# A change to a kernel

A Trainium2 kernel in Tile for eight cores. Each change is traced through the code before it is run; then its result is given, and at the end why.

## The inputs

From the reference program:

~~~python
kernel_name = 'mk_adj_ffn_d1_adj_r2_56a2d4'
~~~

The reference program's inputs, by name, type and shape, before any split over the cores:

~~~text
x: bfloat16 [8, 1024, 128]
adj: bfloat16 [8, 1024, 1024]
nodemask: bfloat16 [8, 1024]
L0_gnn_weight: bfloat16 [5, 128, 128]
L0_gnn_w_ih: bfloat16 [384, 128]
L0_gnn_w_hh: bfloat16 [384, 128]
L0_gnn_b_ih: bfloat16 [384]
L0_gnn_b_hh: bfloat16 [384]
L0_ffn_Wr: bfloat16 [128, 8]
L0_ffn_br: bfloat16 [8]
L0_ffn_W1: bfloat16 [8, 128, 256]
L0_ffn_b1: bfloat16 [8, 256]
L0_ffn_W2: bfloat16 [8, 256, 128]
L0_ffn_b2: bfloat16 [8, 128]
L0_ffn_gamma: bfloat16 [128]
L0_ffn_beta: bfloat16 [128]
~~~

## The kernel

This version passes the check below. Lines that stand in the diff are not repeated here, as marked.

~~~python
import math
from concourse import bass, mybir
from concourse.masks import make_identity
# ... lines 4 to 20 stand in the diff
        "x": (shard, None, None),
# ... lines 22 to 332 stand in the diff
~~~

## The check

Each version is built for the chip and then run in the instruction-level simulator with its race detector on. The run must end, and the outputs must be finite and agree with the reference within bounds. A version can fail by a data race, a semaphore race, a deadlock, NaN or inf, wrong values, a read of memory that it has not written, or a refusal by the build. The simulator fills memory that was never written with NaN and refuses most reads of bytes that still belong to an earlier tile. Tile gives a tile its slot at its first write; tiles of one tag take their slots in the order in which the code first writes them, while other ready work may be reordered; a deadlock over slots is found when the kernel is built.

## Change 1, to the kernel above

~~~diff
--- before.py
+++ after.py
@@ -4,17 +4,20 @@
 ACT = mybir.ActivationFunctionType
 ALU = mybir.AluOpType
 AX = mybir.AxisListType
+ENG = mybir.EngineType
 BF = mybir.dt.bfloat16
 F32 = mybir.dt.float32
 U32 = mybir.dt.uint32
-PSUM = bass.MemoryType.PSUM
 P = 128
 N = 1024
 NB = 8
+NC = 4
+CW = 256
 E = 8
 L = 5
 CORES = [list(range(8))]
 LN_EPS = 1e-5
+EXP_LN_SET = "natural_log_exp_and_others"
 def input_shard_spec():
     shard = ("core_a", "core_b", "hbm")
     return {
@@ -22,311 +25,341 @@
         "adj": (shard, None, None),
         "nodemask": (shard, None),
     }
-def rstd_of(nc, pool, var, n, neghalf, name):
-    ve = pool.tile([P, n], F32, name=name + "_ve")
-    rs = pool.tile([P, n], F32, name=name + "_rs")
-    nc.vector.tensor_scalar(ve[:], var, LN_EPS, None, op0=ALU.add)
-    nc.gpsimd.tensor_tensor(rs[:], ve[:], neghalf[:, :n], op=ALU.pow)
-    return rs
 def kernel(tc, ins, outs):
     nc = tc.nc
     out = outs[0]
     mm = nc.tensor.matmul
+    V = nc.vector
+    S = nc.scalar
+    G = nc.gpsimd
     with (
         tc.sbuf_pool(name="const", bufs=1) as const,
         tc.sbuf_pool(name="work", bufs=2) as work,
+        tc.psum_pool(name="psum", bufs=1) as psum,
     ):
+        def ps(tag, shape, dt=F32):
+            bufs = {"A": 2, "G": 4, "M": 2}[tag]
+            return psum.tile(shape, dt, name="ps" + tag, tag=tag, bufs=bufs)
+        S.preload_act_table_set(EXP_LN_SET)
         xs = const.tile([P, NB, P], BF, name="xs")
-        nc.sync.dma_start(xs[:], ins["x"][0].rearrange("(p b) d -> p b d", b=NB))
-        adj = const.tile([P, NB, N], BF, name="adj")
+        nc.sync.dma_start(xs[:], ins["x"][0].rearrange("(b p) d -> p b d", p=P))
+        wg = const.tile([P, L, P], BF, name="wg")
+        S.dma_start(wg[:], ins["L0_gnn_weight"].rearrange("l d e -> d l e"))
+        adj = [const.tile([P, 2, N], BF, name=f"adj{q}") for q in range(4)]
         adj_src = ins["adj"][0].rearrange("(b p) j -> p b j", p=P)
+        nc.sync.dma_start(adj[0][:], adj_src[:, 0:2, :])
+        nc.sync.dma_start(adj[1][:], adj_src[:, 2:4, :])
         wih = const.tile([P, 3, P], BF, name="wih")
         whh = const.tile([P, 3, P], BF, name="whh")
-        nc.scalar.dma_start(wih[:], ins["L0_gnn_w_ih"].rearrange("(g c) d -> c g d", c=P))
-        nc.scalar.dma_start(whh[:], ins["L0_gnn_w_hh"].rearrange("(g c) d -> c g d", c=P))
-        bias_rows = const.tile([6, P], BF, name="bias_rows")
-        nc.scalar.dma_start(bias_rows[0:3, :], ins["L0_gnn_b_ih"].rearrange("(g c) -> g c", c=P))
-        nc.scalar.dma_start(bias_rows[3:6, :], ins["L0_gnn_b_hh"].rearrange("(g c) -> g c", c=P))
-        wg = const.tile([P, L, P], BF, name="wg")
-        nc.scalar.dma_start(wg[:], ins["L0_gnn_weight"].rearrange("l d e -> d l e"))
-        for b in range(NB):
-            nc.sync.dma_start(adj[:, b, :], adj_src[:, b, :])
-        mask = const.tile([P, NB], BF, name="mask")
-        nc.scalar.dma_start(mask[:], ins["nodemask"][0].rearrange("(p b) -> p b", b=NB))
-        wr = const.tile([P, E], BF, name="wr")
-        nc.scalar.dma_start(wr[:], ins["L0_ffn_Wr"][:, :])
-        rows = const.tile([1, 2 * P + E], BF, name="rows")
-        nc.scalar.dma_start(rows[:, 0:P], ins["L0_ffn_gamma"][:].unsqueeze(0))
-        nc.scalar.dma_start(rows[:, P : 2 * P], ins["L0_ffn_beta"][:].unsqueeze(0))
-        nc.scalar.dma_start(rows[:, 2 * P :], ins["L0_ffn_br"][:].unsqueeze(0))
-        b1r = const.tile([E, 2, P], BF, name="b1r")
-        nc.scalar.dma_start(b1r[:], ins["L0_ffn_b1"].rearrange("e (g f) -> e g f", f=P))
-        b2r = const.tile([E, P], BF, name="b2r")
-        nc.scalar.dma_start(b2r[:], ins["L0_ffn_b2"][:, :])
+        S.dma_start(wih[:], ins["L0_gnn_w_ih"].rearrange("(g c) d -> c g d", c=P))
+        nc.sync.dma_start(adj[2][:], adj_src[:, 4:6, :])
+        S.dma_start(whh[:], ins["L0_gnn_w_hh"].rearrange("(g c) d -> c g d", c=P))
+        nc.sync.dma_start(adj[3][:], adj_src[:, 6:8, :])
         w1 = const.tile([P, E, 2 * P], BF, name="w1")
         nc.sync.dma_start(w1[:], ins["L0_ffn_W1"].rearrange("e d f -> d e f"))
         w2 = const.tile([P, E, 2, P], BF, name="w2")
         nc.sync.dma_start(w2[:], ins["L0_ffn_W2"].rearrange("e (g f) d -> f e g d", f=P))
+        maskT = const.tile([P, N], BF, name="maskT")
+        nc.sync.dma_start(maskT[:], ins["nodemask"][:, :].broadcast_to([P, N]))
         ident = const.tile([P, P], BF, name="ident")
         make_identity(nc, ident[:])
-        identf = const.tile([P, P], F32, name="identf")
-        make_identity(nc, identf[:])
+        mean_w = const.tile([P, P], BF, name="mean_w")
+        V.memset(mean_w[:], 1.0 / P)
+        eps = const.tile([P, 1], F32, name="eps")
+        V.memset(eps[:], LN_EPS)
         ones_row = const.tile([1, P], BF, name="ones_row")
-        nc.vector.memset(ones_row[:], 1.0)
-        neghalf = const.tile([P, NB], F32, name="neghalf")
-        nc.gpsimd.memset(neghalf[:], -0.5)
+        V.memset(ones_row[:], 1.0)
+        bias_rows = const.tile([6, P], BF, name="bias_rows")
+        G.dma_start(bias_rows[0:3, :], ins["L0_gnn_b_ih"].rearrange("(g c) -> g c", c=P))
+        G.dma_start(bias_rows[3:6, :], ins["L0_gnn_b_hh"].rearrange("(g c) -> g c", c=P))
+        rows = const.tile([1, 2 * P + E], BF, name="rows")
+        G.dma_start(rows[:, 0:P], ins["L0_ffn_gamma"][:].unsqueeze(0))
+        G.dma_start(rows[:, P : 2 * P], ins["L0_ffn_beta"][:].unsqueeze(0))
+        G.dma_start(rows[:, 2 * P :], ins["L0_ffn_br"][:].unsqueeze(0))
+        b1r = const.tile([E, 2, P], BF, name="b1r")
+        G.dma_start(b1r[:], ins["L0_ffn_b1"].rearrange("e (g f) -> e g f", f=P))
+        b2r = const.tile([E, P], BF, name="b2r")
+        G.dma_start(b2r[:], ins["L0_ffn_b2"][:, :])
+        wr = const.tile([P, E], BF, name="wr")
+        G.dma_start(wr[:], ins["L0_ffn_Wr"][:, :])
+        neghalf = const.tile([P, 4], F32, name="neghalf")
+        G.memset(neghalf[:], -0.5)
         econst = const.tile([P, E], F32, name="econst")
-        nc.gpsimd.memset(econst[:], math.e)
+        G.memset(econst[:], math.e)
+        ones8 = const.tile([E, P], BF, name="ones8")
+        G.memset(ones8[:], 1.0)
+        def layernorm_T(src, dst, accum=None):
+            pmean = ps("M", [P, CW])
+            mm(pmean[:], lhsT=mean_w[:], rhs=src, start=True, stop=True)
+            xc = work.tile([P, CW], BF, name="xc", bufs=3)
+            V.tensor_tensor(xc[:], src, pmean[:], op=ALU.subtract)
+            sq = work.tile([P, CW], BF, name="sq", bufs=3)
+            V.tensor_tensor(sq[:], xc[:], xc[:], op=ALU.mult)
+            pvar = ps("M", [P, CW])
+            mm(pvar[:], lhsT=mean_w[:], rhs=sq[:], start=True, stop=True)
+            ln = work.tile([P, CW], F32, name="ln", bufs=3)
+            S.activation(ln[:], pvar[:], ACT.Ln, bias=eps[:])
+            rs = work.tile([P, CW], F32, name="rs", bufs=3)
+            S.activation(rs[:], ln[:], ACT.Exp, scale=-0.5)
+            if accum is None:
+                V.tensor_tensor(dst, xc[:], rs[:], op=ALU.mult)
+            else:
+                V.scalar_tensor_tensor(dst, xc[:], 1.0, rs[:], op0=ALU.mult, op1=ALU.mult, accum_out=accum)
+        xT = [const.tile([P, CW], BF, name=f"xT{c}") for c in range(NC)]
+        hT = [work.tile([P, CW], BF, name=f"hT{c}") for c in range(NC)]
+        for c in range(NC):
+            px = ps("G", [P, 2, P], BF)
+            for k in range(2):
+                nc.tensor.transpose(px[:, k, :], xs[:, 2 * c + k, :], ident[:])
+            V.tensor_copy(xT[c][:], px[:].rearrange("p k q -> p (k q)"))
+            layernorm_T(xT[c][:], hT[c][:])
+        S.preload_act_table(ACT.Sigmoid)
         wihT = const.tile([P, 3, P], BF, name="wihT")
         whhT = const.tile([P, 3, P], BF, name="whhT")
-        bias = const.tile([P, 6], F32, name="bias")
+        for src, dst in ((wih, wihT), (whh, whhT)):
+            pt = ps("G", [P, 3, P], BF)
+            for g in range(3):
+                nc.tensor.transpose(pt[:, g, :], src[:, g, :], ident[:])
+            S.copy(dst[:], pt[:])
+        pb = ps("G", [P, 24])
+        mm(pb[:, 0:6], lhsT=bias_rows[:], rhs=ident[0:6, 0:6], start=True, stop=True)
+        for g in range(2):
+            mm(pb[:, 8 + 8 * g : 16 + 8 * g], lhsT=b1r[:, g, :], rhs=ident[0:E, 0:E], start=True, stop=True)
+        bias = const.tile([P, 24], F32, name="bias")
+        V.tensor_copy(bias[:], pb[:])
         brz = const.tile([P, 2], F32, name="brz")
-        b1T = const.tile([P, 2, E], F32, name="b1T")
-        gb = const.tile([P, 2 * P + E], F32, name="gb")
-        hT = const.tile([P, N], BF, name="hT0")
-        with tc.psum_pool(name="ps0", bufs=1) as ps0:
-            pt = ps0.tile([P, 6, P], BF, name="pt")
-            for g in range(3):
-                nc.tensor.transpose(pt[:, g, :], wih[:, g, :], ident[:])
-                nc.tensor.transpose(pt[:, 3 + g, :], whh[:, g, :], ident[:])
-            nc.vector.tensor_copy(wihT[:], pt[:, 0:3, :])
-            nc.vector.tensor_copy(whhT[:], pt[:, 3:6, :])
-            pb = ps0.tile([P, 32], F32, name="pb")
-            mm(pb[:, 0:6], lhsT=bias_rows[:], rhs=ident[0:6, 0:6], start=True, stop=True)
-            for g in range(2):
-                mm(pb[:, 8 + 8 * g : 16 + 8 * g], lhsT=b1r[:, g, :], rhs=ident[0:E, 0:E], start=True, stop=True)
-            nc.vector.tensor_copy(bias[:], pb[:, 0:6])
-            nc.vector.tensor_tensor(brz[:], bias[:, 0:2], bias[:, 3:5], op=ALU.add)
-            nc.vector.tensor_copy(b1T[:], pb[:, 8:24].rearrange("p (g e) -> p g e", e=E))
-            pg = ps0.tile([P, 2 * P + E], F32, name="pg")
-            mm(pg[:], lhsT=ones_row[:], rhs=rows[:], start=True, stop=True)
-            nc.scalar.copy(gb[:], pg[:])
-            st = work.tile([P, NB, 6], F32, name="st")
-            mv = work.tile([P, NB, 2], F32, name="mv")
-            for b in range(NB):
-                nc.vector.bn_stats(st[:, b, :], xs[:, b, :])
-                nc.vector.bn_aggr(mv[:, b, :], st[:, b, :])
-            rs = rstd_of(nc, work, mv[:, :, 1], NB, neghalf, "ln1")
-            xn = const.tile([P, NB, P], BF, name="xn")
-            for b in range(NB):
-                nc.vector.tensor_scalar(
-                    xn[:, b, :], xs[:, b, :], mv[:, b, 0:1], rs[:, b : b + 1], op0=ALU.subtract, op1=ALU.mult
+        V.tensor_tensor(brz[:], bias[:, 0:2], bias[:, 3:5], op=ALU.add)
+        b1T = bias[:, 8:24].rearrange("p (g e) -> p g e", e=E)
+        pg = ps("G", [P, 2 * P])
+        mm(pg[:], lhsT=ones_row[:], rhs=rows[:, 0 : 2 * P], start=True, stop=True)
+        gb = const.tile([P, 2 * P], BF, name="gb")
+        S.copy(gb[:], pg[:])
+        wrf = const.tile([P, E], F32, name="wrf")
+        V.tensor_scalar(wrf[:], wr[:], 1.0 / N, None, op0=ALU.mult)
+        amat = [const.tile([P, 2, N], BF, name=f"amat{q}") for q in range(4)]
+        for q in range(4):
+            V.tensor_scalar(amat[q][:], adj[q][:], 0.0, None, op0=ALU.not_equal)
+        x1T = [const.tile([P, CW], BF, name=f"x1T{c}") for c in range(NC)]
+        def message(l, c, h):
+            pm = ps("M", [P, 2, P])
+            for k in range(2):
+                mm(pm[:, k, :], lhsT=h[c][:, k * P : (k + 1) * P], rhs=wg[:, l, :], start=True, stop=True)
+            ms = work.tile([P, 2, P], BF, name=f"ms{c}")
+            if c % 2 == 0:
+                V.tensor_copy(ms[:], pm[:])
+            else:
+                S.copy(ms[:], pm[:])
+            return ms
+        def aggregate(pa, j, c, ms):
+            for k in range(2):
+                mm(
+                    pa[j][:], lhsT=ms[:, k, :], rhs=amat[c][:, k, j * 512 : (j + 1) * 512],
+                    start=(c == 0 and k == 0), stop=(c == NC - 1 and k == 1),
                 )
-            hv = hT[:].rearrange("d (p b) -> d p b", b=NB)
-            for g in range(2):
-                px = ps0.tile([P, 4, P], BF, name=f"px{g}")
-                for k in range(4):
-                    nc.tensor.transpose(px[:, k, :], xn[:, 4 * g + k, :], ident[:])
-                nc.scalar.copy(hv[:, :, 4 * g : 4 * g + 4], px[:].rearrange("d b p -> d p b"))
-        amat = const.tile([P, NB, N], BF, name="amat")
-        for b in range(NB):
-            nc.vector.tensor_scalar(amat[:, b, :], adj[:, b, :], 0.0, None, op0=ALU.not_equal)
-        with tc.psum_pool(name="psg", bufs=1) as psg:
-            for l in range(L):
-                ms = work.tile([P, NB, P], BF, name="ms")
-                for g in range(2):
-                    pm = psg.tile([P, 4, P], F32, name=f"pm{g}")
-                    for k in range(4):
-                        b = 4 * g + k
-                        mm(pm[:, k, :], lhsT=hT[:, b * P : (b + 1) * P], rhs=wg[:, l, :], start=True, stop=True)
-                    nc.vector.tensor_copy(ms[:, 4 * g : 4 * g + 4, :], pm[:])
-                pa = [psg.tile([P, 512], F32, name=f"pa{j}") for j in range(2)]
-                for g in range(2):
-                    for j in range(2):
-                        for k in range(4):
-                            b = 4 * g + k
-                            mm(
-                                pa[j][:], lhsT=ms[:, b, :], rhs=amat[:, b, j * 512 : (j + 1) * 512],
-                                start=(b == 0), stop=(b == NB - 1),
-                            )
-                hn_new = work.tile([P, N], BF, name="hT")
-                for j in range(2):
-                    js = slice(j * 512, (j + 1) * 512)
-                    ag = work.tile([P, 512], BF, name=f"ag{j}")
-                    nc.scalar.copy(ag[:], pa[j][:])
-                    pr = psg.tile([P, 512], F32, name="pr")
-                    pz = psg.tile([P, 512], F32, name="pz")
-                    pi = psg.tile([P, 512], F32, name="pi")
-                    ph = psg.tile([P, 512], F32, name="ph")
-                    mm(pr[:], lhsT=whhT[:, 0, :], rhs=hT[:, js], start=True, stop=False)
-                    mm(pz[:], lhsT=whhT[:, 1, :], rhs=hT[:, js], start=True, stop=False)
-                    mm(ph[:], lhsT=whhT[:, 2, :], rhs=hT[:, js], start=True, stop=True)
-                    mm(pr[:], lhsT=wihT[:, 0, :], rhs=ag[:], start=False, stop=True)
-                    mm(pz[:], lhsT=wihT[:, 1, :], rhs=ag[:], start=False, stop=True)
-                    mm(pi[:], lhsT=wihT[:, 2, :], rhs=ag[:], start=True, stop=True)
-                    r = work.tile([P, 512], BF, name=f"r{j}")
-                    z = work.tile([P, 512], BF, name=f"z{j}")
-                    nc.scalar.activation(r[:], pr[:], ACT.Sigmoid, bias=brz[:, 0:1])
-                    nc.scalar.activation(z[:], pz[:], ACT.Sigmoid, bias=brz[:, 1:2])
-                    t = work.tile([P, 512], BF, name=f"t{j}")
-                    nc.vector.scalar_tensor_tensor(t[:], ph[:], bias[:, 5:6], r[:], op0=ALU.add, op1=ALU.mult)
-                    t2 = work.tile([P, 512], BF, name=f"t2{j}")
-                    nc.vector.tensor_tensor(t2[:], pi[:], t[:], op=ALU.add)
-                    nn = work.tile([P, 512], BF, name=f"nn{j}")
-                    nc.scalar.activation(nn[:], t2[:], ACT.Tanh, bias=bias[:, 2:3])
-                    zh = work.tile([P, 512], BF, name=f"zh{j}")
-                    nc.gpsimd.tensor_tensor(zh[:], z[:], hT[:, js], op=ALU.mult)
-                    zc = work.tile([P, 512], BF, name=f"zc{j}")
-                    nc.vector.tensor_scalar(zc[:], z[:], -1.0, 1.0, op0=ALU.mult, op1=ALU.add)
-                    v = work.tile([P, 512], BF, name=f"v{j}")
-                    nc.vector.tensor_tensor(v[:], zc[:], nn[:], op=ALU.mult)
-                    nc.vector.tensor_tensor(hn_new[:, js], v[:], zh[:], op=ALU.add)
-                hT = hn_new
-        x1 = const.tile([P, NB, P], F32, name="x1")
-        xn2 = const.tile([P, NB, P], BF, name="xn2")
-        xn2T = const.tile([P, NB, P], BF, name="xn2T")
-        hsum = work.tile([P, 2], F32, name="hsum")
-        with tc.psum_pool(name="ps1", bufs=1) as ps1:
-            hb = hT[:].rearrange("d (p b) -> d b p", b=NB)
-            maskf = work.tile([P, NB], F32, name="maskf")
-            nc.vector.tensor_copy(maskf[:], mask[:])
-            st2 = work.tile([P, NB, 6], F32, name="st2")
-            mv2 = work.tile([P, NB, 2], F32, name="mv2")
-            for g in range(2):
-                px = ps1.tile([P, 4, P], BF, name=f"ph{g}")
-                for k in range(4):
-                    b = 4 * g + k
-                    nc.tensor.transpose(px[:, k, :], hb[:, b, :], ident[:])
-                    nc.vector.scalar_tensor_tensor(
-                        x1[:, b, :], px[:, k, :], maskf[:, b : b + 1], xs[:, b, :], op0=ALU.mult, op1=ALU.add
+        def gate_h(c, h):
+            prz = ps("G", [P, 2, CW])
+            pih = ps("G", [P, 2, CW])
+            mm(prz[:, 0, :], lhsT=whhT[:, 0, :], rhs=h[c][:], start=True, stop=False, skip_group_check=True)
+            mm(prz[:, 1, :], lhsT=whhT[:, 1, :], rhs=h[c][:], start=False, stop=False, skip_group_check=True)
+            mm(pih[:, 1, :], lhsT=whhT[:, 2, :], rhs=h[c][:], start=True, stop=True, skip_group_check=True)
+            return prz, pih
+        def gate_i(prz, pih, ag):
+            mm(prz[:, 0, :], lhsT=wihT[:, 0, :], rhs=ag, start=False, stop=False, skip_group_check=True)
+            mm(prz[:, 1, :], lhsT=wihT[:, 1, :], rhs=ag, start=False, stop=True, skip_group_check=True)
+            mm(pih[:, 0, :], lhsT=wihT[:, 2, :], rhs=ag, start=False, stop=True, skip_group_check=True)
+        def update(l, c, prz, pih, h):
+            r = work.tile([P, CW], BF, name=f"r{c}")
+            z = work.tile([P, CW], BF, name=f"z{c}")
+            S.activation(r[:], prz[:, 0, :], ACT.Sigmoid, bias=brz[:, 0:1])
+            S.activation(z[:], prz[:, 1, :], ACT.Sigmoid, bias=brz[:, 1:2])
+            t = work.tile([P, CW], BF, name=f"t{c}")
+            V.scalar_tensor_tensor(t[:], pih[:, 1, :], bias[:, 5:6], r[:], op0=ALU.add, op1=ALU.mult)
+            t2 = work.tile([P, CW], BF, name=f"t2{c}")
+            V.tensor_tensor(t2[:], pih[:, 0, :], t[:], op=ALU.add)
+            nn = work.tile([P, CW], BF, name=f"nn{c}")
+            S.activation(nn[:], t2[:], ACT.Tanh, bias=bias[:, 2:3])
+            zh = work.tile([P, CW], BF, name=f"zh{c}")
+            G.tensor_tensor(zh[:], z[:], h[c][:], op=ALU.mult)
+            zc = work.tile([P, CW], BF, name=f"zc{c}")
+            V.tensor_scalar(zc[:], z[:], -1.0, 1.0, op0=ALU.mult, op1=ALU.add)
+            if l == L - 1:
+                cs = slice(c * CW, (c + 1) * CW)
+                zcm = work.tile([P, CW], BF, name=f"zcm{c}")
+                V.tensor_tensor(zcm[:], zc[:], maskT[:, cs], op=ALU.mult)
+                zhm = work.tile([P, CW], BF, name=f"zhm{c}")
+                G.tensor_tensor(zhm[:], zh[:], maskT[:, cs], op=ALU.mult)
+                zhx = work.tile([P, CW], BF, name=f"zhx{c}")
+                G.tensor_tensor(zhx[:], zhm[:], xT[c][:], op=ALU.add)
+                zc, zh, dst = zcm, zhx, x1T[c]
+            else:
+                dst = work.tile([P, CW], BF, name=f"hT{c}")
+            v = work.tile([P, CW], BF, name=f"v{c}")
+            V.tensor_tensor(v[:], zc[:], nn[:], op=ALU.mult)
+            V.tensor_tensor(dst[:], v[:], zh[:], op=ALU.add)
+            return dst
+        for l in range(L):
+            pa = [ps("A", [P, 512]) for j in range(2)]
+            ms = [None] * NC
+            for c in range(2):
+                ms[c] = message(l, c, hT)
+                aggregate(pa, 0, c, ms[c])
+                aggregate(pa, 1, c, ms[c])
+            for c in range(2, 4):
+                ms[c] = message(l, c, hT)
+                aggregate(pa, 0, c, ms[c])
+            new = [None] * NC
+            for j in range(2):
+                cc = (2 * j, 2 * j + 1)
+                gates = [gate_h(c, hT) for c in cc]
+                ag = []
+                for i, c in enumerate(cc):
+                    a = work.tile([P, CW], BF, name=f"ag{c}")
+                    if i == 0:
+                        S.copy(a[:], pa[j][:, 0:CW])
+                    else:
+                        V.tensor_copy(a[:], pa[j][:, CW:])
+                    ag.append(a)
+                for i, c in enumerate(cc):
+                    gate_i(*gates[i], ag[i][:])
+                if j == 0:
+                    aggregate(pa, 1, 2, ms[2])
+                    aggregate(pa, 1, 3, ms[3])
+                for i, c in enumerate(cc):
+                    new[c] = update(l, c, *gates[i], hT)
+            hT = new
+        S.preload_act_table_set(EXP_LN_SET)
+        xn2T = [const.tile([P, 512], BF, name=f"xn2T{q}") for q in range(2)]
+        hsum = const.tile([P, NC], F32, name="hsum")
+        for c in range(NC):
+            layernorm_T(x1T[c][:], xn2T[c // 2][:, (c % 2) * CW : (c % 2 + 1) * CW], accum=hsum[:, c : c + 1])
+        hs = work.tile([P, 1], F32, name="hs")
+        V.tensor_reduce(hs[:], hsum[:], axis=AX.X, op=ALU.add)
+        pl = ps("M", [P, E])
+        mm(pl[:], lhsT=ones_row[:], rhs=rows[:, 2 * P :], start=True, stop=False)
+        mm(pl[:], lhsT=hs[:].broadcast_to([P, P]), rhs=wrf[:], start=False, stop=True)
+        nmx = work.tile([P, 1], F32, name="nmx")
+        V.tensor_reduce(nmx[:], pl[:], axis=AX.X, op=ALU.max, negate=True)
+        ex = work.tile([P, E], F32, name="ex")
+        sm = work.tile([P, 1], F32, name="sm")
+        S.activation(ex[:], pl[:], ACT.Exp, bias=nmx[:], accum_out=sm[:])
+        ri = work.tile([P, 1], F32, name="ri")
+        V.reciprocal(ri[:], sm[:])
+        rw = work.tile([P, E], F32, name="rw")
+        V.tensor_scalar(rw[:], ex[:], ri[:], None, op0=ALU.mult)
+        S.preload_act_table(ACT.Gelu)
+        rwall = work.tile([P, 8, E], F32, name="rwall")
+        with tc.collective(replica_groups=CORES, shared_outs=[rwall[:]], sems=1) as cc:
+            inc = cc.remote_dma_broadcast_einops(rwall[:], rw[:], remote_sem=cc.sems[0], repeat="R p f -> S p R f")
+            cc.wait_inc(cc.sems[0], inc, acquire=[rwall[:]])
+        x1b = const.tile([P, 2, 4, P], BF, name="x1b")
+        x1v = [t[:].rearrange("d (p b) -> d b p", b=4) for t in x1T]
+        for q in range(2):
+            px = ps("G", [P, 4, P], BF)
+            for b in range(4):
+                for k in range(2):
+                    nc.tensor.transpose(px[64 * k : 64 * k + 64, b, :], x1v[2 * q + k][:, b, :], ident[:])
+            V.tensor_tensor(
+                x1b[:, q], px[:], gb[:, P:].unsqueeze(1).broadcast_to([P, 4, P]), op=ALU.add
+            )
+        load = work.tile([P, E], F32, name="load")
+        V.tensor_reduce(load[:], rwall[:].rearrange("p r e -> p e r"), axis=AX.X, op=ALU.add)
+        cap = float(math.ceil(8 * N * 1.25 / E))
+        sc = work.tile([P, E], F32, name="sc")
+        V.reciprocal(sc[:], load[:])
+        V.tensor_scalar(sc[:], sc[:], cap / N, 1.0, op0=ALU.mult, op1=ALU.min)
+        ss = work.tile([P, E], F32, name="ss")
+        V.tensor_tensor(ss[:], rw[:], sc[:], op=ALU.mult)
+        top = work.tile([P, 8], F32, name="top")
+        V.max(top[:], ss[:])
+        idx = work.tile([P, 8], U32, name="idx")
+        V.max_index(idx[:], top[:], ss[:])
+        sh = work.tile([P, E], F32, name="sh")
+        V.tensor_scalar(sh[:], top[:], top[:, 0:1], None, op0=ALU.subtract)
+        ex2 = work.tile([P, E], F32, name="ex2")
+        G.tensor_tensor(ex2[:], econst[:], sh[:], op=ALU.pow)
+        sm2 = work.tile([P, 1], F32, name="sm2")
+        V.tensor_reduce(sm2[:], ex2[:], axis=AX.X, op=ALU.add)
+        ri2 = work.tile([P, 1], F32, name="ri2")
+        V.reciprocal(ri2[:], sm2[:])
+        df = work.tile([P, 1], F32, name="df")
+        V.tensor_tensor(df[:], ex2[:, 0:1], ex2[:, 1:2], op=ALU.subtract)
+        th = work.tile([P, 1], F32, name="th")
+        ri2h = work.tile([P, 1], F32, name="ri2h")
+        V.tensor_scalar(ri2h[:], ri2[:], 0.5, None, op0=ALU.mult)
+        S.activation(th[:], df[:], ACT.Tanh, scale=ri2h[:])
+        tw = work.tile([P, 2], F32, name="tw")
+        V.tensor_scalar(tw[:, 0:1], th[:], 0.5, 0.5, op0=ALU.mult, op1=ALU.add)
+        V.tensor_scalar(tw[:, 1:2], th[:], -0.5, 0.5, op0=ALU.mult, op1=ALU.add)
+        wd = work.tile([P, E], F32, name="wd")
+        wd1 = work.tile([P, E], F32, name="wd1")
+        V.tensor_scalar(wd1[:], ss[:], top[:, 0:1], tw[:, 0:1], op0=ALU.is_equal, op1=ALU.mult)
+        V.tensor_scalar(wd[:], ss[:], top[:, 1:2], tw[:, 1:2], op0=ALU.is_equal, op1=ALU.mult)
+        V.tensor_tensor(wd[:], wd[:], wd1[:], op=ALU.add)
+        wdd = work.tile([E, E], F32, name="wdd")
+        V.tensor_tensor(wdd[:], wd[0:E, :], ident[0:E, 0:E], op=ALU.mult)
+        wcol = work.tile([E, 1], F32, name="wcol")
+        V.tensor_reduce(wcol[:], wdd[:], axis=AX.X, op=ALU.add)
+        b2w = work.tile([E, P], BF, name="b2w")
+        V.tensor_scalar(b2w[:], b2r[:], wcol[:], None, op0=ALU.mult)
+        e_pe = []
+        b1s = []
+        w2s = []
+        for k in range(2):
+            e_pe.append(nc.tensor.value_load(idx[0:1, k : k + 1], min_val=0, max_val=E - 1))
+            e_dv = V.value_load(idx[0:1, k : k + 1], min_val=0, max_val=E - 1)
+            bk = work.tile([P, 2], F32, name=f"b1s{k}")
+            V.tensor_copy(bk[:].unsqueeze(2), b1T[:, :, bass.ds(e_dv, 1)])
+            b1s.append(bk)
+            wk = work.tile([P, 2, P], BF, name=f"w2s{k}")
+            V.tensor_scalar(
+                wk[:].unsqueeze(1), w2[:, bass.ds(e_dv, 1), :, :], tw[:, k : k + 1], None, op0=ALU.mult
+            )
+            w2s.append(wk)
+        every = [const.tile([P, 8, 512], BF, name=f"every{q}") for q in range(2)]
+        out_v = out.rearrange("r (q p b) d -> q p r (b d)", q=2, b=4)
+        hids = []
+        for q in range(2):
+            hid = const.tile([P, 4, 512], BF, name=f"hid{q}")
+            for k in range(2):
+                for f in range(2):
+                    pf = ps("G", [P, 512])
+                    mm(
+                        pf[:],
+                        lhsT=w1[:, bass.ds(e_pe[k], 1), f * P : (f + 1) * P].rearrange("p o f -> p (o f)"),
+                        rhs=xn2T[q][:], start=True, stop=True,
                     )
-                    nc.vector.bn_stats(st2[:, b, :], x1[:, b, :])
-                    nc.vector.bn_aggr(mv2[:, b, :], st2[:, b, :])
-            rs2 = rstd_of(nc, work, mv2[:, :, 1], NB, neghalf, "ln2")
-            for g in range(2):
-                pxt = ps1.tile([P, 4, P], BF, name=f"pxt{g}")
-                for k in range(4):
-                    b = 4 * g + k
-                    nc.vector.tensor_scalar(
-                        xn2[:, b, :], x1[:, b, :], mv2[:, b, 0:1], rs2[:, b : b + 1],
-                        op0=ALU.subtract, op1=ALU.mult,
-                    )
-                    nc.tensor.transpose(pxt[:, k, :], xn2[:, b, :], ident[:])
-                nc.scalar.activation(
-                    xn2T[:, 4 * g : 4 * g + 4, :], pxt[:], ACT.Copy, accum_out=hsum[:, g : g + 1]
+                    S.activation(hid[:, 2 * k + f, :], pf[:], ACT.Gelu, bias=b1s[k][:, f : f + 1])
+            hids.append(hid)
+        for q in range(2):
+            hv = hids[q][:].rearrange("f n (p b) -> f n b p", b=4)
+            xv = xn2T[q][:].rearrange("d (p b) -> d b p", b=4)
+            py = ps("A", [P, 4, P])
+            st = work.tile([P, 4, 6], F32, name="st")
+            mv = work.tile([P, 4, 2], F32, name="mv")
+            for b in range(4):
+                mm(py[:, b, :], lhsT=xv[:, b, :], rhs=ident[:], start=True, stop=False)
+                mm(py[:, b, :], lhsT=ones8[:], rhs=b2w[:], start=False, stop=False)
+                for n in range(4):
+                    mm(py[:, b, :], lhsT=hv[:, n, b, :], rhs=w2s[n // 2][:, n % 2, :], start=False, stop=(n == 3))
+                V.bn_stats(st[:, b, :], py[:, b, :])
+                V.bn_aggr(mv[:, b, :], st[:, b, :])
+            ve = work.tile([P, 4], F32, name="ve")
+            V.tensor_scalar(ve[:], mv[:, :, 1], LN_EPS, None, op0=ALU.add)
+            rs = work.tile([P, 4], F32, name="rs3")
+            G.tensor_tensor(rs[:], ve[:], neghalf[:], op=ALU.pow)
+            yn = work.tile([P, 4, P], BF, name="yn")
+            for b in range(4):
+                V.tensor_scalar(
+                    yn[:, b, :], py[:, b, :], mv[:, b, 0:1], rs[:, b : b + 1], op0=ALU.subtract, op1=ALU.mult
                 )
-            x1b = const.tile([P, NB, P], F32, name="x1b")
-            nc.gpsimd.tensor_tensor(
-                x1b[:], x1[:], gb[:, P : 2 * P].unsqueeze(1).broadcast_to([P, NB, P]), op=ALU.add
-            )
-            mean = work.tile([P, 1], F32, name="mean")
-            nc.vector.tensor_tensor(mean[:], hsum[:, 0:1], hsum[:, 1:2], op=ALU.add)
-            nc.vector.tensor_scalar(mean[:], mean[:], 1.0 / N, None, op0=ALU.mult)
-            wrf = work.tile([P, E], F32, name="wrf")
-            nc.vector.tensor_copy(wrf[:], wr[:])
-            pl = ps1.tile([P, E], F32, name="pl")
-            mm(pl[:], lhsT=mean[:].broadcast_to([P, P]), rhs=wrf[:], start=True, stop=True)
-            lg = work.tile([P, E], F32, name="lg")
-            nc.vector.tensor_tensor(lg[:], pl[:], gb[:, 2 * P :], op=ALU.add)
-            def softmax(src, name):
-                mx = work.tile([P, 1], F32, name=name + "mx")
-                nc.vector.tensor_reduce(mx[:], src, axis=AX.X, op=ALU.max)
-                sh = work.tile([P, E], F32, name=name + "sh")
-                nc.vector.tensor_scalar(sh[:], src, mx[:], None, op0=ALU.subtract)
-                ex = work.tile([P, E], F32, name=name + "ex")
-                nc.gpsimd.tensor_tensor(ex[:], econst[:], sh[:], op=ALU.pow)
-                sm = work.tile([P, 1], F32, name=name + "sm")
-                nc.vector.tensor_reduce(sm[:], ex[:], axis=AX.X, op=ALU.add)
-                ri = work.tile([P, 1], F32, name=name + "ri")
-                nc.vector.reciprocal(ri[:], sm[:])
-                rw = work.tile([P, E], F32, name=name + "rw")
-                nc.vector.tensor_scalar(rw[:], ex[:], ri[:], None, op0=ALU.mult)
-                return rw
-            rw = softmax(lg[:], "s1")
-            rwall = work.tile([P, 8, E], F32, name="rwall")
-            with tc.collective(replica_groups=CORES, shared_outs=[rwall[:]], sems=1) as cc:
+            yg = work.tile([P, 4, P], BF, name="yg")
+            V.tensor_tensor(yg[:], yn[:], gb[:, 0:P].unsqueeze(1).broadcast_to([P, 4, P]), op=ALU.mult)
+            fin = work.tile([P, 4, P], BF, name="fin")
+            V.tensor_tensor(fin[:], yg[:], x1b[:, q], op=ALU.add)
+            with tc.collective(replica_groups=CORES, shared_outs=[every[q][:]], sems=1) as cc:
                 inc = cc.remote_dma_broadcast_einops(
-                    rwall[:], rw[:], remote_sem=cc.sems[0], repeat="R p f -> S p R f"
+                    every[q][:], fin[:].rearrange("p b d -> p (b d)"), remote_sem=cc.sems[0],
+                    repeat="R p f -> S p R f",
                 )
-                cc.wait_inc(cc.sems[0], inc, acquire=[rwall[:]])
-            load = work.tile([P, E], F32, name="load")
-            nc.vector.tensor_reduce(load[:], rwall[:].rearrange("p r e -> p e r"), axis=AX.X, op=ALU.add)
-            cap = float(math.ceil(8 * N * 1.25 / E))
-            sc = work.tile([P, E], F32, name="sc")
-            nc.vector.reciprocal(sc[:], load[:])
-            nc.vector.tensor_scalar(sc[:], sc[:], cap / N, 1.0, op0=ALU.mult, op1=ALU.min)
-            ss = work.tile([P, E], F32, name="ss")
-            nc.vector.tensor_tensor(ss[:], rw[:], sc[:], op=ALU.mult)
-            rw2 = softmax(ss[:], "s2")
-            top = work.tile([P, 8], F32, name="top")
-            nc.vector.max(top[:], rw2[:])
-            idx = work.tile([P, 8], U32, name="idx")
-            nc.vector.max_index(idx[:], top[:], rw2[:])
-            df = work.tile([P, 1], F32, name="df")
-            nc.vector.tensor_tensor(df[:], top[:, 0:1], top[:, 1:2], op=ALU.subtract)
-            th = work.tile([P, 1], F32, name="th")
-            nc.scalar.activation(th[:], df[:], ACT.Tanh, scale=0.5)
-            tw = work.tile([P, 2], F32, name="tw")
-            nc.vector.tensor_scalar(tw[:, 0:1], th[:], 0.5, 0.5, op0=ALU.mult, op1=ALU.add)
-            nc.vector.tensor_scalar(tw[:, 1:2], th[:], -0.5, 0.5, op0=ALU.mult, op1=ALU.add)
-            wd = work.tile([P, E], F32, name="wd")
-            w1h = work.tile([P, E], F32, name="w1h")
-            nc.vector.tensor_scalar(w1h[:], rw2[:], top[:, 0:1], tw[:, 0:1], op0=ALU.is_equal, op1=ALU.mult)
-            nc.vector.tensor_scalar(wd[:], rw2[:], top[:, 1:2], tw[:, 1:2], op0=ALU.is_equal, op1=ALU.mult)
-            nc.vector.tensor_tensor(wd[:], wd[:], w1h[:], op=ALU.add)
-            wdd = work.tile([E, E], F32, name="wdd")
-            nc.vector.tensor_tensor(wdd[:], wd[0:E, :], identf[0:E, 0:E], op=ALU.mult)
-            wcol = work.tile([E, 1], F32, name="wcol")
-            nc.vector.tensor_reduce(wcol[:], wdd[:], axis=AX.X, op=ALU.add)
-            b2w = work.tile([E, P], BF, name="b2w")
-            nc.vector.tensor_scalar(b2w[:], b2r[:], wcol[:], None, op0=ALU.mult)
-            ones8 = work.tile([E, P], BF, name="ones8")
-            nc.gpsimd.memset(ones8[:], 1.0)
-        fin = const.tile([P, NB, P], BF, name="fin")
-        with tc.psum_pool(name="ps2", bufs=2) as ps2:
-            hid = []
-            w2s = []
-            for k in range(2):
-                e_pe = nc.tensor.value_load(idx[0:1, k : k + 1], min_val=0, max_val=E - 1)
-                e_dv = nc.vector.value_load(idx[0:1, k : k + 1], min_val=0, max_val=E - 1)
-                b1s = work.tile([P, 2], F32, name=f"b1s{k}")
-                nc.vector.tensor_copy(b1s[:].unsqueeze(2), b1T[:, :, bass.ds(e_dv, 1)])
-                w2k = work.tile([P, 2, P], BF, name=f"w2s{k}")
-                nc.vector.tensor_scalar(
-                    w2k[:].unsqueeze(1), w2[:, bass.ds(e_dv, 1), :, :], tw[:, k : k + 1], None, op0=ALU.mult
-                )
-                w2s.append(w2k)
-                hk = work.tile([P, 2, N], BF, name=f"hid{k}")
-                for f in range(2):
-                    for j in range(2):
-                        pf = ps2.tile([P, 512], F32, name="pf")
-                        mm(
-                            pf[:],
-                            lhsT=w1[:, bass.ds(e_pe, 1), f * P : (f + 1) * P].rearrange("p o f -> p (o f)"),
-                            rhs=xn2T[:, 4 * j : 4 * j + 4, :].rearrange("p b q -> p (b q)"),
-                            start=True, stop=True,
-                        )
-                        nc.scalar.activation(
-                            hk[:, f, j * 512 : (j + 1) * 512], pf[:], ACT.Gelu, bias=b1s[:, f : f + 1]
-                        )
-                hid.append(hk)
-            st3 = work.tile([P, NB, 6], F32, name="st3")
-            mv3 = work.tile([P, NB, 2], F32, name="mv3")
-            ys = const.tile([P, NB, P], F32, name="ys")
-            for b in range(NB):
-                py = ps2.tile([P, P], F32, name="py")
-                bs = slice(b * P, (b + 1) * P)
-                mm(py[:], lhsT=xn2T[:, b, :], rhs=ident[:], start=True, stop=False)
-                mm(py[:], lhsT=ones8[:], rhs=b2w[:], start=False, stop=False)
-                for k in range(2):
-                    for f in range(2):
-                        mm(py[:], lhsT=hid[k][:, f, bs], rhs=w2s[k][:, f, :], start=False, stop=(k == 1 and f == 1))
-                nc.scalar.copy(ys[:, b, :], py[:])
-                nc.vector.bn_stats(st3[:, b, :], ys[:, b, :])
-                nc.vector.bn_aggr(mv3[:, b, :], st3[:, b, :])
-            rs3 = rstd_of(nc, work, mv3[:, :, 1], NB, neghalf, "ln3")
-            for b in range(NB):
-                yn = work.tile([P, P], F32, name="yn")
-                nc.vector.tensor_scalar(
-                    yn[:], ys[:, b, :], mv3[:, b, 0:1], rs3[:, b : b + 1], op0=ALU.subtract, op1=ALU.mult
-                )
-                nc.vector.tensor_tensor(yn[:], yn[:], gb[:, 0:P], op=ALU.mult)
-                nc.vector.tensor_tensor(fin[:, b, :], yn[:], x1b[:, b, :], op=ALU.add)
-        every = const.tile([P, 8, NB * P], BF, name="every")
-        with tc.collective(replica_groups=CORES, shared_outs=[every[:]], sems=1) as cc:
-            inc = cc.remote_dma_broadcast_einops(
-                every[:], fin[:].rearrange("p b d -> p (b d)"), remote_sem=cc.sems[0],
-                repeat="R p f -> S p R f",
-            )
-            cc.wait_inc(cc.sems[0], inc, acquire=[every[:]])
-        nc.sync.dma_start(out.rearrange("r (p b) d -> p r (b d)", b=NB), every[:])
+                cc.wait_inc(cc.sems[0], inc, acquire=[every[q][:]])
+            nc.sync.dma_start(out_v[q], every[q][:])
~~~

### Trace

1. Hunks in order.
- Header: adds `ENG`, `NC = 4`, `CW = 256`, `EXP_LN_SET`; drops `PSUM`.
- Removes `rstd_of`; adds one PSUM pool with tags A (2), G (4) and M (2).
- Loads: `x` is now `(b p)`; `adj` becomes four tiles; `maskT` is a broadcast load; the small rows move to the gpsimd queue.
- New `layernorm_T` in transposed layout, with Ln and Exp on ScalarE.
- Setup: `wihT`, `whhT`, then `pb` (24 columns), `bias` widened to [P, 24], and `b1T` as a view of `bias`.
- GNN: `message`, `aggregate`, `gate_h`, `gate_i`, `update` over four chunks; `prz` and `pih` each hold two halves of one bank.
- Tail: router with `accum_out`, top-2 taken from `ss`, transposes into partition halves, `py` with four groups, two output collectives.

2. PSUM space. A, G and M take 2 + 4 + 2 = 8 slots. The largest tiles are `[P, 2, CW]` F32 = 2 x 256 x 4 = 2048 bytes, `[P, 512]` F32 = 2048 bytes and `[P, 4, P]` F32 = 2048 bytes. Each is one bank, so eight banks fill PSUM exactly.

3. Node order. `"(b p) d -> p b d"` puts node b*128+p in `xs[p, b]`. Chunk c transposes blocks 2c and 2c+1, so `xT[c]` holds nodes 256c to 256c+255. `adj_src[:, 2c:2c+2]` carries the same rows into `amat[c]`. For c = 3, k = 1 this is block 7 in both. At the output, x1T chunk 2q+k, p' in 0..63 and b give node 512q + 256k + 4p' + b, which with p = 64k + p' matches `"r (q p b) d"`. The order agrees.

4. Layernorm. `mean_w` is 1/128, exact in bf16, and `pmean` is the mean over d on every partition. The subtract reads one PSUM operand. `Ln(pvar + eps)` then `Exp(-0.5 * ln)` gives the reciprocal root. `eps` is written by `V.memset` first. M slots cycle `pmean`, `pvar`; each is released by a reader that needs no later M tile, so no cycle of slots arises.

5. Setup tiles of tag G in write order: px for c = 0, 1, 2, 3; pt for `wih`, pt for `whh`; then `pb`. The four slots are thus all used once by px tiles of 2 x 128 x 2 = 512 bytes per partition, and two are reused by pt tiles of 768 bytes. `pb` is the seventh G tile, so it takes a slot that an earlier G tile held. In plain rotation that is the slot of px for c = 2.

6. Which columns of `pb` are written? `mm(pb[:, 0:6], ...)` writes 0 to 5. `mm(pb[:, 8 + 8 * g : 16 + 8 * g], ...)` writes 8 to 15 at g = 0 and 16 to 23 at g = 1. Columns 6 and 7, bytes 24 to 31 of each partition, have no writer. Does `start=True` write them? The Trainium skill's PSUM page says such a matmul clears the written bits over the bank and leaves data it does not write unchanged. So these bytes keep their old content.

7. Who reads them? `V.tensor_copy(bias[:], pb[:])` copies all 24 columns. The removed code copied `pb[:, 0:6]` and `pb[:, 8:24]` apart and skipped the gap. Now bytes 24 to 31 are read. Under any slot choice among the four, an earlier px or pt wrote those bytes (512 or 768 bytes from the slot's start), so they belong to an earlier tile. The simulator refuses exactly this read. That columns 6 and 7 of `bias` are never used (`brz` uses 0:2 and 3:5, `bias[:, 2:3]`, `bias[:, 5:6]`, `b1T` uses 8:24) does not help, since the refusal falls on the copy itself.

8. Gates. `prz[:, 0]` has `start=True`, which clears the bank's bits; `prz[:, 1]` with `start=False` then overwrites, and the `wihT` products accumulate. `pih[:, 1]` starts the bank and `pih[:, 0]` overwrites on clear bits after `ag` exists. Four G tiles serve each j, and all are read in `update` before the next j writes. `pa[1]` takes c = 0, 1 early and c = 2, 3 within j = 0, starting once and stopping at c = 3, k = 1.

9. State slots. `hT{c}` has two slots: the layernorm tile is first, layer 0's output second, and layer 1's output reuses the first after its layer-0 readers end. At l = 4 the output goes to `x1T[c]` as v*mask + (z*h*mask + x), which is the masked residual.

10. Router. `hsum` gets four chunk sums, `wrf` carries 1/N and `br` enters by the first matmul of `pl`. Whether the `accum_out` of `scalar_tensor_tensor` adds is not settled by the Trainium skill. `top` holds all eight sorted scores, so the sum of `ex2` is the full softmax denominator and `ri2h` supplies 0.5 over it; the Tanh argument matches the old one.

11. Tail. Each transpose takes [P, 64] to 64 partitions at start 0 or 64, both legal column tiles. In `py`, group b = 1 clears the bits of the bank, but group b = 0 has stopped, and `bn_stats` on b = 0 shares the bank, so Tile orders it between. `every[q]` is a separate tile per q with its own collective, so no reuse is open there.

12. Weighing. The copy of `pb` reads two columns that no instruction of this tile writes, in a bank slot earlier tiles used, and it does so on every schedule. It stands in setup, ahead of the router and the outputs. Nothing found in the build-time shapes or slots precedes it. The forecast is a refused read of another tile's bytes at `V.tensor_copy(bias[:], pb[:])`.

Verdict before the run: it reads memory that it has not written, or goes out of bounds (chance of passing: 6 in 100).

### Result

The version read memory that it had not written, or went out of bounds.

~~~text
concourse.bass_interp.WorkerFailure: Worker process crashed during simulation: 1 (exit code 1), 2 (exit code 1), 3 (exit code 1), 4 (exit code 1), 5 (exit code 1), 6 (exit code 1), 7 (exit code 1), 8 (exit code 1)
Worker 1 raised RuntimeError: Attempt to read data for psum tensor psG_245 (id: 15) accessed memory that's potentially conflicting with
- psG_198 (line 42, id: 7)
(The other workers' errors are in this exception's `raised`, and on stderr.)
~~~

## Trying a fix

Steps 5 to 7 found it. Counting PSUM tiles in code order, id 15 (`psG_245`) is `pb` and id 7 (`psG_198`) is `px` of c = 2. The repair here reads only the written columns 0:6 and 8:24; later readers use no others.

~~~diff
--- before.py
+++ after.py
@@ -127,5 +127,6 @@
             mm(pb[:, 8 + 8 * g : 16 + 8 * g], lhsT=b1r[:, g, :], rhs=ident[0:E, 0:E], start=True, stop=True)
         bias = const.tile([P, 24], F32, name="bias")
-        V.tensor_copy(bias[:], pb[:])
+        V.tensor_copy(bias[:, 0:6], pb[:, 0:6])
+        V.tensor_copy(bias[:, 8:24], pb[:, 8:24])
         brz = const.tile([P, 2], F32, name="brz")
         V.tensor_tensor(brz[:], bias[:, 0:2], bias[:, 3:5], op=ALU.add)
~~~

Both copies read only columns that the three matmuls of `pb` wrote, so no byte of the earlier `px` is touched. Columns 6 and 7 of `bias` stay unwritten, but `brz`, the bias operands and `b1T` skip them. No slot or space changes. The remaining risk lies in what the crash hid: the `start=False` halves of the gates, the accumulated router sums and the order of the two output collectives. None shows a fault in the code, so a pass is likely. Chance of passing: 84 in 100.

The patched version passed the check.

The run confirms that the split copy removes the refused read, and that the accumulated router sums, the gates and the output collectives, which the crash had hidden, stay within the check; the patched version was not run on a chip. The patch cures the fault and adds no order beyond what the copies need. It gives up the single copy for two. Zeroing columns 6 and 7 of `pb` before one whole copy would be another place to mend.

## Why change 1 failed

The deciding rule is the checker's, and comes from the message: most reads, this copy among them, may not touch bytes that still belong to an earlier tile, even where the values are never used. A matmul with `start=True` does not claim the rest of its bank, since by the PSUM page it clears bits and not data.

Before the change the copies took `pb[:, 0:6]` and `pb[:, 8:24]` apart, so no instruction read the gap.

On a chip (not run) the stale values would land in `bias` columns 6 and 7, which no line uses, so only the checker objects.

The trace in hindsight. The forecast of the trace was right, and by the real cause. Steps 5 to 7 decided it, and they hold: seventh G tile on four slots, columns 6 and 7 unwritten, whole-tile copy. Step 5 took rotation only as an example, and step 7 held for any slot.

Step 10 left open whether the `accum_out` of `scalar_tensor_tensor` gives the sum. The failing run does not settle it; the patched version keeps that line and passes, so it works in the simulator there. No second fault was named, and none showed.

To carry over. When separate slice copies out of a PSUM tile are merged into one whole-tile copy, list the columns each matmul writes and look for gaps, above all where the tile's tag reuses slots.
